# A change to a kernel

A Trainium2 kernel in raw Bass. Each change is traced through the code before it is run; then its result is given, and at the end why.

## The inputs

From the reference program:

~~~python
kernel_name = 'mk_perceiver_d1_seqx_r4_77a807'
~~~

The reference program's inputs, by name, type and shape:

~~~text
x: float32 [64, 32, 256]
ctx_768: float32 [64, 257, 192]
mask_1x1xSxS2_bk0: bool [1, 1, 32, 257]
L0_xattn_ln_gamma: float32 [256]
L0_xattn_ln_beta: float32 [256]
L0_xattn_Wq: float32 [256, 1024]
L0_xattn_Wkv: float32 [192, 2048]
L0_xattn_Wo: float32 [1024, 256]
L0_xattn_bo: float32 [256]
L0_attn_ln_gamma: float32 [256]
L0_attn_ln_beta: float32 [256]
L0_attn_W_qkv: float32 [256, 768]
L0_attn_b_qkv: float32 [768]
L0_attn_W_proj: float32 [256, 256]
L0_attn_b_proj: float32 [256]
L0_ffn_W_r: float32 [256, 256]
L0_ffn_W_k: float32 [256, 256]
L0_ffn_W_v: float32 [256, 256]
L0_ffn_mu_r: float32 [256]
L0_ffn_mu_k: float32 [256]
~~~

## The kernel

This version passes the check below. Parts that the changes do not touch are left out, as marked.

~~~python
from contextlib import ExitStack
import concourse.bass as bass
from concourse import mybir
ALU = mybir.AluOpType
ACT = mybir.ActivationFunctionType
AX = mybir.AxisListType
F32 = mybir.dt.float32
F32R = mybir.dt.float32r
I32 = mybir.dt.int32
U8 = mybir.dt.uint8
P = 128
NB, NQ, DM = 64, 32, 256
NK, DC = 257, 192
NKF = 256
NH, DH = 16, 64
SH, SD = 16, 16
GB = 8
NG = NB // GB
TOK = GB * NQ
XT_TILES = TOK // P
HT = 4
NT = NH // HT
NPAIR = NH // 2
NCTX = 4
EPS = 1e-5
BIG = 3.0e38
MASKED = 1.0e30
# ... lines 28 to 50 stand in the diff
    with ExitStack() as es:
        def sb(name, shape, dt=F32):
# ... lines 53 to 69 left out
        G1, B1, G2, B2, MUR, MUK, MUR1, MUK1 = range(8)
# ... lines 71 to 77 left out
        headm = sb("headm", [P, 8])
# ... lines 79 to 81 left out
        left_h = sb("left_h", [P, 2, NB], F32R)
        left_l = sb("left_l", [P, 2, NB], F32R)
        leftr = sb("leftr", [P, 2, 16, GB])
        cx_in = [sb(f"cx_in{r}", [P, 2, 256]) for r in range(NCTX)]
        cT_h = [sb(f"cT_h{r}", [P, 2, NK + 1], F32R) for r in range(2)]
        cT_l = [sb(f"cT_l{r}", [P, 2, NK + 1], F32R) for r in range(2)]
# ... lines 88 to 95 left out
        prT = sb("prT", [P, 2, NH * NQ])
# ... lines 97 to 101 left out
        xn = sb("xn", [P, 2, DM])
# ... lines 103 to 105 left out
        x1 = sb("x1", [P, 2, DM])
        x2 = x1
        hn = sb("hn", [P, 2, DM])
        hT = sb("hT", [P, 2, TOK])
        q2T = sb("q2T", [P, 2, TOK])
        kT2 = hn
        kM = sb("kM", [P, 2, 8, P])
# ... lines 113 to 121 left out
        st = sb("st", [P, 3, 2, 6])
        mv = sb("mv", [P, 3, 2, 2])
        lw = sb("lw", [P, 3, 4, 2])
        li = sb("li", [P, 3, 2], I32)
        stage = acm[:].rearrange("p h t -> p (h t)")
# ... lines 127 to 136 left out
        probT, ac_main, ac_tail, aux, pre, post = (psum(n) for n in ("probT", "ac_main", "ac_tail", "aux", "pre", "post"))
# ... lines 138 to 143 left out
        x_in, xres_in, stored = sem("x_in"), sem("xres_in"), sem("stored")
        ctx_loaded = [sem(f"ctx_loaded{r}") for r in range(NCTX)]
        left_ready, col_ready = sem("left_ready"), sem("col_ready")
        aux_full, aux_free = sem("aux_full"), sem("aux_free")
        pre_full, pre_free = sem("pre_full"), sem("pre_free")
        post_full, post_free = sem("post_full"), sem("post_free")
        qk_full, qk_upper, qk_split, ctx_upper, kM_ready = (sem(n) for n in ("qk_full", "qk_upper", "qk_split", "ctx_upper", "kM_ready"))
        scores_done, scores_masked, exp_done = sem("scores_done"), sem("scores_masked"), sem("exp_done")
        recip_done, probs_ready, lastp_ready = sem("recip_done"), sem("probs_ready"), sem("lastp_ready")
        probT_full, probT_copied = sem("probT_full"), sem("probT_copied")
        ac_done, acm_copied, act_copied = sem("ac_done"), sem("acm_copied"), sem("act_copied")
        ln_link = [sem(f"ln_link{n}") for n in range(3)]
        ln_ready = [sem(f"ln_ready{n}") for n in range(3)]
# ... lines 157 to 165 left out
        def after(eng, s, value):
            if isinstance(value, int) and value <= 0:
                return
            eng.wait_ge(s, value)
        def alone(eng):
            eng.sem_inc(waits_passed)
        def nth(jobs, name, g):
            return g * len(jobs) + jobs.index(name) + 1
        def groups(eng, group):
            group(0, True, False)
            group(1, True, True)
# ... lines 177 to 190 stand in the diff
        N_WEIGHTS, N_STAGED, N_SMALL, N_SETUP, N_ZEROED = 7, 7, 9, 9, 5
        @block.sync
        def _(sp):
            def load_ctx(b, slot):
                rows = ctx_in[bass.ds(b, 1), 0:NKF, :].rearrange("o (k p) c -> p (o k) c", p=P)
# ... lines 196 to 199 left out
            sp.dma_start(xn[:], token_rows(x_rows, 0)).then_inc(x_in, 16)
            sp.dma_start(wk_main, Wkv[0:P, 0:NH * DH]).then_inc(staged_in, 16)
            sp.dma_start(wk_tail, Wkv[P:DC, 0:NH * DH]).then_inc(staged_in, 16)
            sp.dma_start(left_in[:, 0:DC], ctx_in[:, NKF, :]).then_inc(staged_in, 16)
            sp.dma_start(left_in[:, DC:256], ctx_in[:, NKF, P:DC]).then_inc(staged_in, 16)
# ... lines 205 to 245 left out
            sp.wait_ge(stored, 16 * NG)
        @block.gpsimd
        def _(pool):
# ... lines 249 to 255 left out
            for r in range(2):
                pool.memset(cT_h[r][:, :, NK].bitcast(F32), 0.0)
                last = pool.memset(cT_l[r][:, :, NK].bitcast(F32), 0.0)
# ... lines 259 to 269 stand in the diff
                for t in (2 * half, 2 * half + 1):
                    p = pr[j % 2][:, t, :]
                    last = pool.tensor_scalar(p, p, rsum[:, j % 2, t:t + 1], poison[:, 0:1], ALU.mult, ALU.mult)
                last.then_inc(probs_ready, 1)
                if half == 1:
                    if j == 0:
                        after(pool, aux_full, g * len(AUX))
                    pool.wait_ge(probs_ready, 2 * (g * GB + j) + 2)
                    alone(pool)
                    pool.tensor_copy(lastp[:, :, j], pr[j % 2][:, :, NKF]).then_inc(lastp_ready, 1)
            def job(name, g):
                if name == "XB":
                    pool.wait_ge(xres_in, 16 * (g + 1))
# ... lines 283 to 302 stand in the diff
            def group(g, has_pre, has_post):
# ... lines 304 to 330 stand in the diff
            pe.wait_ge(staged_in, 16 * N_STAGED)
            pe.transpose(banks[0][:, 0:NB], left_in[:, 0:P], ident[0:NB, 0:NB])
# ... lines 333 to 354 left out
            def pre_job(name, g):
                after(pe, pre_free, nth(PRE, name, g) - 1)
                if name == "XT":
                    after(pe, qk_split, g * len(QK))
                if name == "XT":
                    pe.wait_ge(ln_ready[0], g + 1)
                    last = transposes(pre, xn)
                else:
                    n = int(name[1])
                    for i in range(2):
                        for k in range(2):
                            last = pe.matmul(pre[:, i * TOK:(i + 1) * TOK], wq[:, k, (2 * n + i) * P:(2 * n + i + 1) * P],
                                             xnT[:, k, :], start=(k == 0), stop=(k == 1))
                last.then_inc(pre_full, 1)
# ... lines 369 to 417 left out
            def prob_transposes(g, j, half):
                n = 2 * (g * GB + j) + half
                pe.wait_ge(probs_ready, n + 1)
                after(pe, probT_copied, n)
                for m in range(2):
                    for i in range(2):
                        last = pe.transpose(probT[:, m * 256 + i * P:m * 256 + (i + 1) * P],
                                            pr[j % 2][:, 2 * half + i, m * P:(m + 1) * P], ident[:])
                last.then_inc(probT_full, 1)
            def weigh(g, j):
                pe.wait_ge(probT_copied, 2 * (g * GB + j) + 2)
                after(pe, acm_copied, g * GB + j)
                after(pe, act_copied, g * GB + j)
                c = cx_in[j % NCTX]
                for m in range(2):
                    pe.matmul(ac_main[:], c[:, m, 0:P], prT[:, m, :], start=(m == 0), stop=(m == 1))
                    by_pair = prT[:, m, :].rearrange("p (n r q) -> p n r q", r=2, q=NQ)
                    for r in range(2):
                        last = pe.matmul(ac_tail[r * 64:r * 64 + 64, 0:TOK], c[:, m, P:DC], by_pair[:, :, r, :],
                                         start=(m == 0), stop=(m == 1))
                last.then_inc(ac_done, 1)
            def post_job(name, g):
                if name not in POST:
# ... lines 441 to 447 stand in the diff
                        pe.wait_ge(acm_copied, (g + 1) * GB)
                        pe.wait_ge(act_copied, (g + 1) * GB)
                        pe.wait_ge(aux_free, (g + 1) * len(AUX))
                    for i in range(2):
                        p, half = 2 * n + i, slice(i * TOK, (i + 1) * TOK)
                        for r in range(2):
                            pe.matmul(post[r * 64:r * 64 + 64, half], wvn[:, (2 * p + r) * DH:(2 * p + r + 1) * DH],
# ... lines 455 to 521 left out
                elif name == "FV":
                    pe.wait_ge(ka_ready, g + 1)
                    for a in range(2):
                        for k in range(2):
# ... lines 526 to 567 stand in the diff
        @block.scalar
        def _(act):
            act.wait_ge(setup_full, 1)
            act.activation(left[:].rearrange("p k b -> p (k b)"), banks[0][:, 0:2 * NB], ACT.Copy)
            act.activation(left_h[:].rearrange("p k b -> p (k b)"), banks[0][:, 0:2 * NB], ACT.Copy).then_inc(left_upper, 1)
            for n, w in enumerate((wrT, wkT, wvT)):
                act.wait_ge(setup_full, 6 + n)
                act.activation(w[:].rearrange("p k d -> p (k d)"), banks[5 + n][:], ACT.Copy).then_inc(setup_copied, 1)
            act.wait_ge(small_in, 16 * N_SMALL)
            def pre_job(name, g):
                act.wait_ge(pre_full, nth(PRE, name, g))
                if name == "XT":
                    for k in range(2):
                        last = act.activation(xnT[:, k, :], pre[:, k * TOK:(k + 1) * TOK], ACT.Identity,
                                              bias=cols[:, B1, k:k + 1], scale=cols[:, G1, k:k + 1])
                else:
                    n = int(name[1])
                    last = act.activation(qT[:, 2 * n:2 * n + 2, :].rearrange("p n t -> p (n t)"), pre[:], ACT.Copy)
                last.then_inc(pre_free, 1)
            def qk_copy(n, g):
                act.wait_ge(qk_full, g * len(QK) + n + 1)
                kind, p = QK[n]
                src = qk_bank[n % 3][:].rearrange("p (i b q) -> p b i q", i=2, q=NQ)
                if kind == "main":
                    dst = qk_h[:, :, 2 * p * NQ:(2 * p + 2) * NQ].rearrange("p b (i q) -> p b i q", q=NQ)
                    act.activation(dst, src, ACT.Copy).then_inc(qk_upper, 1)
                else:
                    for r in range(2):
                        rows = slice(r * 64, r * 64 + 64)
# ... lines 597 to 606 stand in the diff
                    after(act, probT_full, 2 * (g * GB + j - 1))
# ... lines 608 to 630 stand in the diff
                if name[:2] == "OT":
                    n = int(name[2])
                    last = act.activation(qT[:, 2 * n:2 * n + 2, :].rearrange("p n t -> p (n t)"), post[:], ACT.Copy)
                elif name == "T2":
                    for k in range(2):
                        last = act.activation(hT[:, k, :], post[:, k * TOK:(k + 1) * TOK], ACT.Identity,
                                              bias=cols[:, B2, k:k + 1], scale=cols[:, G2, k:k + 1])
# ... lines 638 to 647 left out
                elif name == "T4":
                    for k in range(2):
                        last = act.activation(cvT[:, k, :], post[:, k * TOK:(k + 1) * TOK], ACT.Identity, bias=bcol[:, 4 + k:5 + k])
                elif name == "T3":
                    last = act.activation(x3T[:, :, :, 1:NQ + 1], post[:].rearrange("p (k b q) -> p k b q", k=2, q=NQ), ACT.Copy)
                elif name == "FK":
# ... lines 654 to 689 stand in the diff
        @block.vector
        def _(dve):
            dve.wait_ge(ident_made, 2)
            dve.tensor_reduce(headm[:], ident[:].rearrange("p (h d) -> p h d", d=16), AX.X, ALU.add).then_inc(consts_made, 1)
            dve.tensor_reduce(seqm[:], ident[0:NQ, 0:NQ].rearrange("p (t b) -> p b t", b=GB), AX.X, ALU.add).then_inc(consts_made, 1)
            dve.tensor_reduce(leftm[:], ident[:].rearrange("p (r t b) -> p t r b", r=4, b=GB), AX.X, ALU.add).then_inc(consts_made, 1)
            dve.wait_ge(mask_in, 64)
            dve.tensor_reduce(poison[:, 1:2], mraw[:], AX.X, ALU.max).then_inc(consts_made, 1)
            dve.tensor_scalar(mbias[:], mraw[:], -MASKED, MASKED, ALU.mult, ALU.add).then_inc(consts_made, 1)
# ... lines 699 to 701 left out
            dve.tensor_tensor(poison[:, 0:1], poison[:, 0:1], poison[:, 1:2], ALU.mult).then_inc(setup_copied, 1)
            dve.wait_ge(left_upper, 1)
            dve.tensor_tensor(left_l[:].rearrange("p k b -> p (k b)"), banks[0][:, 0:2 * NB],
                              left_h[:].rearrange("p k b -> p (k b)"), ALU.subtract).then_inc(setup_copied, 1)
            dve.wait_ge(zeroed, 2)
            for n in range(4):
                dve.wait_ge(setup_full, 2 + n)
                src = banks[1 + n][:, 0:2 * DC].rearrange("p (i c) -> p i c", i=2)
                for r in range(2):
                    half = slice(r * 64, r * 64 + 64)
                    dst = nwk[half].rearrange("p (n r) c -> p n r c", r=2)[:, 2 * n:2 * n + 2, r, :]
# ... lines 713 to 745 stand in the diff
                src = qk_bank[n % 3][:].rearrange("p (i b q) -> p b i q", i=2, q=NQ)
                if kind == "main":
                    upper, dst = (t[:, :, 2 * p * NQ:(2 * p + 2) * NQ].rearrange("p b (i q) -> p b i q", q=NQ) for t in (qk_h, qk_l))
                    dve.tensor_tensor(dst, src, upper, ALU.subtract).then_inc(qk_split, 1)
                else:
                    heads = qk_t[:, :, 2 * p * NQ:(2 * p + 4) * NQ].rearrange("p b (i r q) -> p b i r q", r=2, q=NQ)
                    for r in range(2):
# ... lines 753 to 762 stand in the diff
                after(dve, exp_done, n - 1)
                alone(dve)
                dve.tensor_tensor_reduce(sm[:, t % 2, :], score[t % 2][:, 0:NK], mbias[:], DH ** -0.5, BIG,
                                         ALU.add, ALU.min, nmx[:, j % 2, t:t + 1]).then_inc(scores_masked, 1)
            def reciprocals(g, j, half):
# ... lines 768 to 777 stand in the diff
                                ac_tail[:, 0:TOK].rearrange("p (n q) -> p n q", q=NQ)).then_inc(act_copied, 1)
            def aux_job(name, g):
                if name[:2] == "LV":
                    n = int(name[2])
                    dve.wait_ge(aux_full, nth(AUX, name, g))
                    keep = leftm[:, 2 * n:2 * n + 2].rearrange("p t r -> p (t r)").unsqueeze(2).broadcast_to([P, 8, DH])
                    dve.tensor_tensor(lv[:, 8 * n:8 * n + 8, :], aux[:].rearrange("p (h d) -> p h d", d=DH), keep,
                                      ALU.mult).then_inc(aux_free, 1)
                elif name == "LT":
                    dve.wait_ge(aux_full, nth(AUX, name, g))
                    for r in range(4):
                        own = aux[0:NQ, r * NQ:(r + 1) * NQ].unsqueeze(1).broadcast_to([NQ, GB, NQ])
                        last = dve.tensor_tensor(spread[r * NQ:(r + 1) * NQ], own,
# ... lines 791 to 797 stand in the diff
                elif name in ("WO0", "WO1"):
                    a = int(name[2])
                    dve.wait_ge(post_full, nth(POST, name, g))
# ... lines 801 to 818 stand in the diff
                    rows = post[:].rearrange("p (h k) -> p h k", k=NQ)
                    dve.tensor_reduce(smx[:, a, :], rows, AX.X, ALU.max).then_inc(smx_ready, 1)
                    dve.wait_ge(smx_ready, 2 * g + a + 1)
                    dve.tensor_tensor(sc[:, a], rows, smx[:, a, :].unsqueeze(2).broadcast_to([P, SH, NQ]),
                                      ALU.subtract).then_inc(post_free, 1)
                elif name[:2] == "SM":
                    a = int(name[2])
                    dve.wait_ge(sexp_done, 2 * g + a + 1)
                    dve.tensor_reduce(ssm[:, a, :], sc[:, a], AX.X, ALU.add).then_inc(ssum_done, 1)
# ... lines 828 to 831 left out
                elif name == "VR":
                    dve.wait_ge(post_full, nth(POST, name, g))
# ... lines 834 to 837 left out
                    last.then_inc(post_free, 1)
                elif name == "PJ":
                    dve.wait_ge(post_full, nth(POST, name, g))
# ... lines 841 to 855 stand in the diff
                            last = dve.scalar_tensor_tensor(out=mix[:, 2 * s + k, :].rearrange("p (b q) -> p b q", q=NQ),
                                                            in0=x3T[:, k, :, 1:NQ + 1], scalar=cols[:, mu, k:k + 1],
                                                            in1=mixt[:, 2 * s + k, :].rearrange("p (b q) -> p b q", q=NQ),
                                                            op0=ALU.mult, op1=ALU.add)
                    last.then_inc(mixed, 1)
                elif name == "FR":
                    dve.wait_ge(post_full, nth(POST, name, g))
                    after(dve, y_ready, g)
                    dve.tensor_scalar(er.rearrange("p a c -> p (a c)"), post[:], EXP_MAX, None, ALU.max).then_inc(post_free, 1)
                elif name == "SG":
                    dve.wait_ge(er_exp, g + 1)
                    dve.tensor_scalar(er, er, 1.0, None, ALU.add).then_inc(er_one, 1)
                    dve.wait_ge(er_one, g + 1)
                    dve.reciprocal(er, er).then_inc(r_ready, 1)
                elif name == "FV":
                    dve.wait_ge(post_full, nth(POST, name, g))
# ... lines 872 to 924 stand in the diff
_OUTS = [((NB, NQ, DM), "float32")]
def kernel(**inputs):
# ... lines 927 to 932 left out
    for name in _INS:
        a = _np.ascontiguousarray(inputs[name])
        arrays[f"in_{name}_dram"] = a
        args.append(nc.dram_tensor(f"in_{name}_dram", a.shape, _mybir.dt.from_np(a.dtype), kind="ExternalInput").ap())
    for i, (shape, dtype) in enumerate(_OUTS):
        dt = _mybir.dt.from_np(_np.dtype(dtype))
        args.append(nc.dram_tensor(f"out_{i}_dram", shape, dt, kind="ExternalOutput").ap())
# ... lines 940 to 942 left out
~~~

## The check

Each version is built for the chip and then run in the instruction-level simulator with its race detector on. The run must end, and the outputs must be finite and agree with the reference within bounds. A version can fail by a data race, a semaphore race, a deadlock, NaN or inf, wrong values, a read of memory that it has not written, or a refusal by the build. The simulator fills memory that was never written with NaN and refuses most reads of bytes that still belong to an earlier tile. The race detector takes semaphore waits and drains, with what follows from them, as order. Queue order serves between TensorE's matmuls and transposes, except in the row-tile case below; on another engine it does not order a compute instruction's write after an earlier compute instruction's read, whatever the distance. It also counts as data races, when nothing orders them, two engines on one PSUM bank and 32-partition quadrant, reads included; two matmuls from different row tiles of one tiling mode into one bank and quadrant; and two Pool instructions in which different Q7 cores both read or both write the same 16 partitions, the cores being counted from each operand's start partition. A wait on an engine's compute instruction covers its earlier compute instructions. Most reads of SBUF or PSUM bytes last written under another tensor's name are refused, padding included.

## Change 1, to the kernel above

~~~diff
--- before.py
+++ after.py
@@ -28,23 +28,30 @@
 EXP_MAX = -87.0
 RSQRT_SEED = float(0x5F3759DF)
 NEWTON = 3
-AUX = [f"CT{j}" for j in range(GB)] + ["LV0", "LV1", "LT"]
 QK = [job for p in range(0, NPAIR, 2) for job in (("main", p), ("main", p + 1), ("tail", p))]
-PRE = ["XT", "Q0", "Q1", "Q2", "Q3"]
-POST = ["OT0", "OT1", "OT2", "OT3", "WO0", "WO1", "T2", "QT", "KT", "VR", "SC0", "SC1",
-        "PT0", "PT1", "PV", "T4", "PJ", "T3", "FR", "FK", "FV"]
-GAPS = [
-    [["XB", "OT0"], [], ["OT1"], [], ["OT2"], [], ["OT3"], []],
-    [["WO0"], [], [], ["WO1"], [], ["LN1"], [], []],
-    [["T2"], [], ["XT"], [], ["QT"], ["Q0"], [], ["KT"]],
-    [["KM0"], ["VR"], [], ["SC0"], ["Q1", "KM1"], [], ["SC1"], ["SM0"]],
-    [["SM1"], ["Q2"], [], ["PT0"], [], ["PT1"], [], ["PV"]],
-    [[], ["Q3"], ["T4"], [], ["PJ"], [], [], []],
-    [["T3"], ["MIX"], [], [], ["FR"], ["LV0"], ["FK"], []],
-    [["LV1"], ["SG"], [], ["FV"], [], [], [], []],
+STEPS = [
+    "CT XB OT0 S0 R1 N1 P0 OT1 S1 S2 R0 OT2 P1 N0 S3 OT3 AC".split(),
+    "CT WO0 S0 R1 N1 P0 S1 WO1 S2 R0 P1 B0 N0 S3 B1 AC B2".split(),
+    "CT B3 B4 S0 R1 T2 N1 P0 XT S1 S2 R0 QT P1 N0 X1 Q0 S3 AC KT".split(),
+    "CT KM0 S0 R1 VR N1 P0 KM1 S1 SC0 S2 E0 R0 Q1 P1 KM2 N0 S3 SC1 KM3 AC SM0 E1 W0".split(),
+    "CT SM1 W1 S0 R1 Q2 N1 P0 S1 PT0 S2 R0 P1 PT1 N0 S3 AC PV".split(),
+    "CT S0 R1 Q3 N1 P0 T4 S1 S2 R0 PJ P1 C0 N0 S3 C1 AC C2".split(),
+    "CT C3 C4 T3 S0 R1 M0 N1 P0 M1 S1 S2 R0 FR P1 LV0 N0 EZ S3 FK KA AC A0 A1".split(),
+    "LV1 S0 R1 SG N1 P0 A2 S1 FV YO A3 S2 R0 P1 A4 N0 S3 AC".split(),
+    "R1 N1 K0 P0 K1 K2 P1 K3 K4 K5 AC K6 CT LT K7 K8 K9 K10 K11".split(),
 ]
-TILE_AT = {1: 0, 3: 1, 4: 2, 6: 3}
-HALF_AT = {2: 0, 5: 1}
+FLOW = [name for step in STEPS for name in step]
+AUX = ["CT0"]
+for j, step in enumerate(STEPS[:GB]):
+    AUX += [f"CT{j + 1}" if name == "CT" else name for name in step if name in ("CT", "LV0", "LV1")]
+AUX.append("LT")
+PRE = [name for name in FLOW if name in ("XT", "Q0", "Q1", "Q2", "Q3")]
+POST = [name for name in FLOW if name in (
+    "OT0", "OT1", "OT2", "OT3", "WO0", "WO1", "T2", "QT", "KT", "VR", "SC0", "SC1", "PT0", "PT1", "PV", "T4",
+    "PJ", "T3", "FR", "FK", "FV")]
+FOR_PRE = PRE + ["A0", "A1", "A2", "A3", "A4"] + [f"K{n}" for n in range(len(QK))]
+CORE = ("CT", "S0", "S1", "S2", "S3", "R0", "R1", "N0", "N1", "P0", "P1", "AC", "LV0", "LV1", "LT")
+ON_DVE = ("OT1", "OT3", "P0")
 LN_LINKS = 5 + 3 * NEWTON
 def perceiver_layer(nc, x, ctx_in, mask, g1, be1, Wq, Wkv, Wo, bo, g2, be2, Wqkv, bqkv, Wproj, bproj,
                     Wr, Wk, Wv, mur, muk, out):
@@ -177,14 +184,24 @@
             with eng.Fori(2, NG - 1) as g:
                 group(g, True, True)
             group(NG - 1, False, True)
-        def jobs_at(j, piece, has_pre, has_post):
-            for name in GAPS[j][piece]:
-                if name in PRE or name == "LN1":
-                    if has_pre:
-                        yield name
-                elif name in AUX:
-                    yield name
-                elif has_post:
+        def group_jobs(g, has_pre, has_post):
+            for j, step in enumerate(STEPS):
+                for name in step:
+                    if name in CORE:
+                        if not (j == 0 and name in ("R1", "N1", "P0", "P1", "AC")) and not (j == GB and name == "CT" and not has_pre):
+                            yield j, name, g
+                    elif name in FOR_PRE:
+                        if has_pre:
+                            yield j, name, g + 1
+                    elif has_post:
+                        yield j, name, g - 1
+        def next_sequence(g, j):
+            return g * GB + j + 1 if j < GB else (g + 1) * GB
+        def next_context(g, j):
+            return (f"CT{j + 1}", g) if j < GB - 1 else ("CT0", g + 1)
+        def closing_jobs():
+            for name in FLOW:
+                if name not in CORE and name not in FOR_PRE:
                     yield name
         es.enter_context(nc.allow_non_contiguous_dma(reason="per-channel vectors, one element to a partition"))
         block = es.enter_context(nc.Block())
@@ -259,11 +276,11 @@
             last.then_inc(zeroed, 1)
             pool.memset(vb[:], 0.0).then_inc(zeroed, 1)
             pool.memset(x3T[:, :, :, 0], 0.0).then_inc(zeroed, 1)
-            def columns(g, j):
-                after(pool, scores_done, g * GB * NT + (j - 1) * NT)
+            def columns(b, j):
+                after(pool, scores_done, (b - 1) * NT)
                 alone(pool)
-                pool.tensor_copy(cT_h[j % 2][:, :, NKF], left_h[:, :, bass.ds(g * GB + j, 1)].rearrange("p k o -> p (k o)"))
-                pool.tensor_copy(cT_l[j % 2][:, :, NKF], left_l[:, :, bass.ds(g * GB + j, 1)].rearrange("p k o -> p (k o)")).then_inc(col_ready, 1)
+                pool.tensor_copy(cT_h[j % 2][:, :, NKF], left_h[:, :, bass.ds(b, 1)].rearrange("p k o -> p (k o)"))
+                pool.tensor_copy(cT_l[j % 2][:, :, NKF], left_l[:, :, bass.ds(b, 1)].rearrange("p k o -> p (k o)")).then_inc(col_ready, 1)
             def normalise(g, j, half):
                 pool.wait_ge(recip_done, 2 * (g * GB + j) + half + 1)
                 alone(pool)
@@ -283,20 +300,20 @@
                     for a in range(2):
                         last = pool.tensor_tensor(xb[:, a, :], xb[:, a, :], bo_row[:], ALU.add)
                     last.then_inc(xb_ready, 1)
-                elif name == "T2":
+                elif name == "X1":
                     pool.wait_ge(post_free, nth(POST, "WO1", g))
                     for a in range(2):
                         last = pool.tensor_tensor(xb[:, a, :], x1[:, a, :], bp_row[:], ALU.add)
                     last.then_inc(x1b_ready, 1)
-                elif name in ("SM0", "SM1"):
-                    a = int(name[2])
+                elif name in ("W0", "W1"):
+                    a = int(name[1])
                     pool.wait_ge(srecip_done, 2 * g + a + 1)
                     pool.tensor_tensor(sc[:, a], sc[:, a], rs2[:, a, :].unsqueeze(2).broadcast_to([P, SH, NQ]),
                                        ALU.mult).then_inc(p2_ready, 1)
-                elif name == "FK":
+                elif name == "KA":
                     pool.wait_ge(post_free, nth(POST, "FK", g))
                     pool.tensor_tensor(ka, kr, kr, ALU.mult).then_inc(ka_ready, 1)
-                elif name == "FV":
+                elif name == "YO":
                     pool.wait_ge(post_free, nth(POST, "FV", g))
                     after(pool, stored, 16 * g)
                     pool.tensor_tensor(yo[:], er, x2[:], ALU.add).then_inc(y_ready, 1)
@@ -304,27 +321,21 @@
                 after(pool, aux_full, g * len(AUX))
                 alone(pool)
                 pool.tensor_copy(leftr[:], left[:, :, bass.ds(g * GB, GB)].unsqueeze(2).broadcast_to([P, 2, 16, GB])).then_inc(left_ready, 1)
-                columns(g, 0)
-                for j in range(GB):
-                    for piece in range(8):
-                        if piece == 0 and j < GB - 1:
-                            columns(g, j + 1)
-                        if piece == 2 and j > 0:
-                            normalise(g, j - 1, 1)
-                        if piece == 5:
-                            normalise(g, j, 0)
-                        for name in jobs_at(j, piece, has_pre, has_post):
-                            job(name, g - 1)
-                normalise(g, GB - 1, 1)
+                for j, name, own in group_jobs(g, has_pre, has_post):
+                    if name == "CT":
+                        columns(next_sequence(g, j), j + 1)
+                    elif name in ("N0", "N1"):
+                        half = int(name[1])
+                        normalise(g, j - half, half)
+                    else:
+                        job(name, own)
             pool.wait_ge(setup_copied, N_SETUP)
             pool.wait_ge(consts_made, 7)
             pool.wait_ge(weights_in, 16 * N_WEIGHTS)
+            columns(0, 0)
             groups(pool, group)
-            for j in range(GB):
-                for piece in range(8):
-                    for name in jobs_at(j, piece, False, True):
-                        if name not in AUX:
-                            job(name, NG - 1)
+            for name in closing_jobs():
+                job(name, NG - 1)
         @block.tensor
         def _(pe):
             pe.wait_ge(ident_made, 2)
@@ -441,7 +452,7 @@
                     return
                 after(pe, post_free, nth(POST, name, g) - 1)
                 if name[:2] == "SC":
-                    pe.wait_ge(kM_ready, 2 * g + int(name[2]) + 1)
+                    pe.wait_ge(kM_ready, 4 * g + 2 * int(name[2]) + 2)
                 if name[:2] == "OT":
                     n = int(name[2])
                     if n == 0:
@@ -526,42 +537,29 @@
                             last = pe.matmul(post[:, a * DM:(a + 1) * DM], ka[:, k, a * P:(a + 1) * P], wvT[:, k, :],
                                              start=(k == 0), stop=(k == 1))
                 last.then_inc(post_full, 1)
-            def job(name, g):
-                if name in PRE:
-                    pre_job(name, g + 1)
-                elif name in AUX:
-                    aux_job(name, g)
-                else:
-                    post_job(name, g - 1)
             def group(g, has_pre, has_post):
-                aux_job("CT0", g)
-                for j in range(GB):
-                    for piece in range(8):
-                        if piece == 0 and j < GB - 1:
-                            aux_job(f"CT{j + 1}", g)
-                        elif piece in TILE_AT:
-                            scores(g, j, TILE_AT[piece])
-                        elif piece in HALF_AT and j > 0:
-                            prob_transposes(g, j - 1, HALF_AT[piece])
-                        elif piece == 7 and j > 0:
-                            weigh(g, j - 1)
-                        for name in jobs_at(j, piece, has_pre, has_post):
-                            job(name, g)
-                for n in range(len(QK)):
-                    if n == 1:
-                        prob_transposes(g, GB - 1, 0)
-                    if n == 3:
-                        prob_transposes(g, GB - 1, 1)
-                    if n == 6:
-                        weigh(g, GB - 1)
-                    if n == 7:
-                        aux_job("LT", g)
-                    if has_pre:
-                        qk_job(n, g + 1)
+                for j, name, own in group_jobs(g, has_pre, has_post):
+                    if name == "CT":
+                        aux_job(*next_context(g, j))
+                    elif name in ("LV0", "LV1", "LT"):
+                        aux_job(name, g)
+                    elif name in ("S0", "S1", "S2", "S3"):
+                        scores(g, j, int(name[1]))
+                    elif name in ("P0", "P1"):
+                        prob_transposes(g, j - 1, int(name[1]))
+                    elif name == "AC":
+                        weigh(g, j - 1)
+                    elif name in PRE:
+                        pre_job(name, own)
+                    elif name[0] == "K" and name in FOR_PRE:
+                        qk_job(int(name[1:]), own)
+                    else:
+                        post_job(name, own)
             for name in PRE:
                 pre_job(name, 0)
             for n in range(len(QK)):
                 qk_job(n, 0)
+            aux_job("CT0", 0)
             groups(pe, group)
             for name in POST:
                 post_job(name, NG - 1)
@@ -597,10 +595,11 @@
                         dst = qk_t[rows, :, 2 * p * NQ:(2 * p + 4) * NQ].rearrange("p b (i r q) -> p b i r q", r=2, q=NQ)[:, :, :, r]
                         last = act.activation(dst, src[rows], ACT.Copy)
                     last.then_inc(qk_upper, 1)
-            def context(g, j):
-                act.wait_ge(aux_full, nth(AUX, f"CT{j}", g))
-                after(act, scores_done, g * GB * NT + (j - 1) * NT)
-                act.activation(cT_h[j % 2][:, :, 0:NKF], aux[:].rearrange("p (k m) -> p k m", k=2), ACT.Copy).then_inc(ctx_upper, 1)
+            def context(b, name, g):
+                act.wait_ge(aux_full, nth(AUX, name, g))
+                after(act, scores_done, (b - 1) * NT)
+                r = int(name[2]) % 2
+                act.activation(cT_h[r][:, :, 0:NKF], aux[:].rearrange("p (k m) -> p k m", k=2), ACT.Copy).then_inc(ctx_upper, 1)
             def exponent(g, j, t):
                 act.wait_ge(scores_masked, g * GB * NT + j * NT + t + 1)
                 if t == 0:
@@ -608,23 +607,26 @@
                     after(act, lastp_ready, g * GB + j - 1)
                 act.activation(pr[j % 2][:, t, :], sm[:, t % 2, :], ACT.Exp, bias=nmx[:, j % 2, t:t + 1], scale=-1.0,
                                accum_out=ssum[:, j % 2, t:t + 1]).then_inc(exp_done, 1)
-            def prob_copy(g, j):
-                act.wait_ge(probT_full, 2 * (g * GB + j) + 2)
-                act.activation(prT[:, :, 256:512], probT[:].rearrange("p (m c) -> p m c", m=2), ACT.Copy).then_inc(probT_copied, 1)
+            def prob_copy(g, j, half):
+                act.wait_ge(probT_full, 2 * (g * GB + j) + half + 1)
+                if half == 0:
+                    after(act, ac_done, g * GB + j)
+                act.activation(prT[:, :, half * 256:(half + 1) * 256], probT[:].rearrange("p (m c) -> p m c", m=2),
+                               ACT.Copy).then_inc(probT_copied, 1)
             def weighed(g, j):
                 act.wait_ge(ac_done, g * GB + j + 1)
                 act.activation(acm[:, :, j * NQ:(j + 1) * NQ], ac_main[:].rearrange("p (h q) -> p h q", q=NQ),
                                ACT.Copy).then_inc(acm_copied, 1)
             def post_job(name, g):
-                if name not in ("OT0", "OT2", "T2", "QT", "KT", "SC0", "SC1", "PT0", "PT1", "PV", "T4", "T3", "FK", "FR"):
+                if name in ON_DVE or name not in ("OT0", "OT1", "OT2", "OT3", "T2", "QT", "KT", "E0", "E1", "PT0", "PT1", "PV", "T4", "T3", "FK", "EZ"):
                     return
-                if name[:2] == "SC":
-                    a = int(name[2])
-                    act.wait_ge(post_free, nth(POST, name, g))
+                if name in ("E0", "E1"):
+                    a = int(name[1])
+                    act.wait_ge(post_free, nth(POST, f"SC{a}", g))
                     act.activation(sc[:, a], sc[:, a], ACT.Exp, scale=float(SD) ** -0.5).then_inc(sexp_done, 1)
                     return
-                if name == "FR":
-                    act.wait_ge(post_free, nth(POST, name, g))
+                if name == "EZ":
+                    act.wait_ge(post_free, nth(POST, "FR", g))
                     act.activation(er, er, ACT.Exp, scale=-1.0).then_inc(er_exp, 1)
                     return
                 act.wait_ge(post_full, nth(POST, name, g))
@@ -654,36 +656,28 @@
                     after(act, ka_ready, g)
                     last = act.activation(kr.rearrange("p k t -> p (k t)"), post[:], ACT.Relu)
                 last.then_inc(post_free, 1)
-            def job(name, g):
-                if name in PRE:
-                    pre_job(name, g + 1)
-                elif name not in AUX:
-                    post_job(name, g - 1)
             def group(g, has_pre, has_post):
-                context(g, 0)
-                for j in range(GB):
-                    for piece in range(8):
-                        if piece == 0 and j < GB - 1:
-                            context(g, j + 1)
-                        elif piece in TILE_AT:
-                            exponent(g, j, TILE_AT[piece])
-                        elif piece == 5 and j > 0:
-                            prob_copy(g, j - 1)
-                        elif piece == 7 and j > 0:
-                            weighed(g, j - 1)
-                        for name in jobs_at(j, piece, has_pre, has_post):
-                            job(name, g)
-                for n in range(len(QK)):
-                    if n == 3:
-                        prob_copy(g, GB - 1)
-                    if n == 6:
-                        weighed(g, GB - 1)
-                    if has_pre:
-                        qk_copy(n, g + 1)
+                for j, name, own in group_jobs(g, has_pre, has_post):
+                    if name == "CT":
+                        context(next_sequence(g, j), *next_context(g, j))
+                    elif name in ("S0", "S1", "S2", "S3"):
+                        exponent(g, j, int(name[1]))
+                    elif name in ("P0", "P1"):
+                        if name not in ON_DVE:
+                            prob_copy(g, j - 1, int(name[1]))
+                    elif name == "AC":
+                        weighed(g, j - 1)
+                    elif name in PRE:
+                        pre_job(name, own)
+                    elif name[0] == "K" and name in FOR_PRE:
+                        qk_copy(int(name[1:]), own)
+                    elif name not in CORE:
+                        post_job(name, own)
             for name in PRE:
                 pre_job(name, 0)
             for n in range(len(QK)):
                 qk_copy(n, 0)
+            context(0, "CT0", 0)
             groups(act, group)
             for name in POST:
                 post_job(name, NG - 1)
@@ -713,33 +707,42 @@
                     dve.tensor_scalar(dst, src[half, :, 0:P], -1.0, None, ALU.mult)
                     last = dve.tensor_scalar(nwkt[half, 2 * n:2 * n + 2, r * 64:r * 64 + 64], src[half, :, P:DC], -1.0, None, ALU.mult)
                 last.then_inc(setup_copied, 1)
-            def layer_norm(n, g, src, dst, scale, shift):
-                links = [0]
-                def link(ins):
-                    links[0] += 1
-                    ins.then_inc(ln_link[n], 1)
-                    dve.wait_ge(ln_link[n], g * LN_LINKS + links[0])
+            def layer_norm(n, stage, g, src, dst, scale, shift):
+                def linked(i):
+                    dve.wait_ge(ln_link[n], g * LN_LINKS + i)
                 w, y, q = lw[:, n, 0, :], lw[:, n, 1, :], lw[:, n, 2, :]
-                dve.bn_stats(st[:, n, 0, :], src[:, 0, :])
-                link(dve.bn_stats(st[:, n, 1, :], src[:, 1, :]))
-                alone(dve)
-                dve.bn_aggr(mv[:, n, 0, :], st[:, n, 0, :])
-                link(dve.bn_aggr(mv[:, n, 1, :], st[:, n, 1, :]))
-                link(dve.tensor_scalar(w, mv[:, n, :, 1], scale, shift, ALU.mult, ALU.add))
-                link(dve.tensor_scalar(li[:, n, :], w.bitcast(I32), 1, None, ALU.logical_shift_right))
-                link(dve.tensor_scalar(y.bitcast(I32), li[:, n, :], -1.0, RSQRT_SEED, ALU.mult, ALU.add))
-                for _ in range(NEWTON):
-                    link(dve.tensor_tensor(q, y, y, ALU.mult))
-                    link(dve.scalar_tensor_tensor(out=q, in0=q, scalar=-0.5, in1=w, op0=ALU.mult, op1=ALU.mult))
-                    link(dve.scalar_tensor_tensor(out=y, in0=q, scalar=1.5, in1=y, op0=ALU.add, op1=ALU.mult))
-                assert links[0] == LN_LINKS
-                for a in range(2):
-                    last = dve.tensor_scalar(dst[:, a, :], src[:, a, :], mv[:, n, a, 0:1], y[:, a:a + 1],
-                                             ALU.subtract, ALU.mult)
-                last.then_inc(ln_ready[n], 1)
-            def norm_input(g):
-                dve.wait_ge(x_in, 16 * (g + 1))
-                layer_norm(0, g, xn, xn, 1.0 + EPS, EPS * EPS)
+                if stage == 0:
+                    dve.bn_stats(st[:, n, 0, :], src[:, 0, :])
+                    dve.bn_stats(st[:, n, 1, :], src[:, 1, :]).then_inc(ln_link[n], 1)
+                    linked(1)
+                    alone(dve)
+                    dve.bn_aggr(mv[:, n, 0, :], st[:, n, 0, :])
+                    dve.bn_aggr(mv[:, n, 1, :], st[:, n, 1, :]).then_inc(ln_link[n], 1)
+                elif stage < 4:
+                    if stage == 1:
+                        linked(2)
+                        dve.tensor_scalar(w, mv[:, n, :, 1], scale, shift, ALU.mult, ALU.add).then_inc(ln_link[n], 1)
+                        linked(3)
+                        dve.tensor_scalar(li[:, n, :], w.bitcast(I32), 1, None, ALU.logical_shift_right).then_inc(ln_link[n], 1)
+                        linked(4)
+                        dve.tensor_scalar(y.bitcast(I32), li[:, n, :], -1.0, RSQRT_SEED, ALU.mult, ALU.add).then_inc(ln_link[n], 1)
+                    i = 5 + 3 * (stage - 1)
+                    linked(i)
+                    dve.tensor_tensor(q, y, y, ALU.mult).then_inc(ln_link[n], 1)
+                    linked(i + 1)
+                    dve.scalar_tensor_tensor(out=q, in0=q, scalar=-0.5, in1=w, op0=ALU.mult, op1=ALU.mult).then_inc(ln_link[n], 1)
+                    linked(i + 2)
+                    dve.scalar_tensor_tensor(out=y, in0=q, scalar=1.5, in1=y, op0=ALU.add, op1=ALU.mult).then_inc(ln_link[n], 1)
+                else:
+                    linked(LN_LINKS)
+                    for a in range(2):
+                        last = dve.tensor_scalar(dst[:, a, :], src[:, a, :], mv[:, n, a, 0:1], y[:, a:a + 1],
+                                                 ALU.subtract, ALU.mult)
+                    last.then_inc(ln_ready[n], 1)
+            def norm_input(stage, g):
+                if stage == 0:
+                    dve.wait_ge(x_in, 16 * (g + 1))
+                layer_norm(0, stage, g, xn, xn, 1.0 + EPS, EPS * EPS)
             def qk_lower(n, g):
                 dve.wait_ge(qk_upper, g * len(QK) + n + 1)
                 kind, p = QK[n]
@@ -753,10 +756,11 @@
                         own, other = slice(r * 64, r * 64 + 64), slice(64 - r * 64, 128 - r * 64)
                         last = dve.tensor_tensor(heads[other, :, :, r], src[own], heads[own, :, :, r], ALU.subtract)
                     last.then_inc(qk_split, 1)
-            def ctx_lower(g, j):
-                dve.wait_ge(ctx_upper, g * GB + j + 1)
-                dve.tensor_tensor(cT_l[j % 2][:, :, 0:NKF], aux[:].rearrange("p (k m) -> p k m", k=2),
-                                  cT_h[j % 2][:, :, 0:NKF], ALU.subtract).then_inc(aux_free, 1)
+            def ctx_lower(b, name, g):
+                dve.wait_ge(ctx_upper, b + 1)
+                r = int(name[2]) % 2
+                dve.tensor_tensor(cT_l[r][:, :, 0:NKF], aux[:].rearrange("p (k m) -> p k m", k=2),
+                                  cT_h[r][:, :, 0:NKF], ALU.subtract).then_inc(aux_free, 1)
             def mask_scores(g, j, t):
                 n = g * GB * NT + j * NT + t
                 dve.wait_ge(scores_done, n + 1)
@@ -768,10 +772,11 @@
                 dve.wait_ge(exp_done, g * GB * NT + j * NT + 2 * half + 2)
                 s = slice(2 * half, 2 * half + 2)
                 dve.reciprocal(rsum[:, j % 2, s], ssum[:, j % 2, s]).then_inc(recip_done, 1)
-            def prob_copy(g, j):
-                dve.wait_ge(probT_full, 2 * (g * GB + j) + 1)
-                after(dve, ac_done, g * GB + j)
-                dve.tensor_copy(prT[:, :, 0:256], probT[:].rearrange("p (m c) -> p m c", m=2)).then_inc(probT_copied, 1)
+            def prob_copy(g, j, half):
+                dve.wait_ge(probT_full, 2 * (g * GB + j) + half + 1)
+                if half == 0:
+                    after(dve, ac_done, g * GB + j)
+                dve.tensor_copy(prT[:, :, half * 256:(half + 1) * 256], probT[:].rearrange("p (m c) -> p m c", m=2)).then_inc(probT_copied, 1)
             def weighed(g, j):
                 dve.wait_ge(ac_done, g * GB + j + 1)
                 dve.tensor_copy(act_[:, :, j * NQ:(j + 1) * NQ],
@@ -791,7 +796,7 @@
                                                  seqm[:].unsqueeze(2).broadcast_to([NQ, GB, NQ]), ALU.mult)
                     last.then_inc(aux_free, 1)
             def post_job(name, g):
-                if name in ("OT1", "OT3"):
+                if name[:2] == "OT" and name in ON_DVE:
                     n = int(name[2])
                     dve.wait_ge(post_full, nth(POST, name, g))
                     dve.tensor_copy(qT[:, 2 * n:2 * n + 2, :].rearrange("p n t -> p (n t)"), post[:]).then_inc(post_free, 1)
@@ -801,18 +806,18 @@
                     dve.wait_ge(xb_ready, g + 1)
                     after(dve, y_ready, g)
                     dve.tensor_tensor(x1[:, a, :], post[:, 0:DM], xb[:, a, :], ALU.add).then_inc(post_free, 1)
-                    if a == 1:
-                        dve.wait_ge(post_free, nth(POST, name, g))
-                        layer_norm(1, g, x1, hn, 1.0 + EPS, EPS * EPS)
+                elif name[0] == "B":
+                    if name == "B0":
+                        dve.wait_ge(post_free, nth(POST, "WO1", g))
+                    layer_norm(1, int(name[1]), g, x1, hn, 1.0 + EPS, EPS * EPS)
                 elif name[:2] == "KM":
-                    a = int(name[2])
-                    dve.wait_ge(post_free, nth(POST, "KT", g))
-                    if a == 1:
+                    a, c = divmod(int(name[2]), 2)
+                    if name == "KM0":
+                        dve.wait_ge(post_free, nth(POST, "KT", g))
+                    if name == "KM2":
                         dve.wait_ge(post_full, nth(POST, "SC0", g))
-                    for c in range(2):
-                        last = dve.tensor_tensor(kM[:, c], kT2[:, c, a * P:(a + 1) * P].unsqueeze(1).broadcast_to([P, 8, P]),
-                                                 headm[:].unsqueeze(2).broadcast_to([P, 8, P]), ALU.mult)
-                    last.then_inc(kM_ready, 1)
+                    dve.tensor_tensor(kM[:, c], kT2[:, c, a * P:(a + 1) * P].unsqueeze(1).broadcast_to([P, 8, P]),
+                                      headm[:].unsqueeze(2).broadcast_to([P, 8, P]), ALU.mult).then_inc(kM_ready, 1)
                 elif name[:2] == "SC":
                     a = int(name[2])
                     dve.wait_ge(post_full, nth(POST, name, g))
@@ -841,15 +846,18 @@
                     dve.wait_ge(x1b_ready, g + 1)
                     dve.tensor_tensor(x2[:].rearrange("p a c -> p (a c)"), post[:], xb[:].rearrange("p a c -> p (a c)"),
                                       ALU.add).then_inc(post_free, 1)
-                    dve.wait_ge(post_free, nth(POST, name, g))
-                    layer_norm(2, g, x2, hn, 1.0, EPS)
-                elif name == "MIX":
+                elif name[0] == "C":
+                    if name == "C0":
+                        dve.wait_ge(post_free, nth(POST, "PJ", g))
+                    layer_norm(2, int(name[1]), g, x2, hn, 1.0, EPS)
+                elif name == "M0":
                     dve.wait_ge(post_free, nth(POST, "T3", g))
                     for s, (mu, mu1) in enumerate(((MUR, MUR1), (MUK, MUK1))):
                         for k in range(2):
                             last = dve.tensor_scalar(mixt[:, 2 * s + k, :].rearrange("p (b q) -> p b q", q=NQ),
                                                      x3T[:, k, :, 0:NQ], cols[:, mu1, k:k + 1], None, ALU.mult)
                     last.then_inc(half_mixed, 1)
+                elif name == "M1":
                     dve.wait_ge(half_mixed, g + 1)
                     for s, (mu, mu1) in enumerate(((MUR, MUR1), (MUK, MUK1))):
                         for k in range(2):
@@ -872,53 +880,40 @@
                     dve.wait_ge(r_ready, g + 1)
                     dve.tensor_tensor(er.rearrange("p a c -> p (a c)"), post[:], er.rearrange("p a c -> p (a c)"),
                                       ALU.mult).then_inc(post_free, 1)
-            def job(name, g):
-                if name == "LN1":
-                    norm_input(g + 1)
-                elif name in AUX:
-                    aux_job(name, g)
-                elif name not in PRE:
-                    post_job(name, g - 1)
             def group(g, has_pre, has_post):
-                ctx_lower(g, 0)
-                for j in range(GB):
-                    for piece in range(8):
-                        if piece == 0 and j < GB - 1:
-                            ctx_lower(g, j + 1)
-                        if piece in TILE_AT:
-                            mask_scores(g, j, TILE_AT[piece])
-                        elif piece == 2 and j > 0:
-                            prob_copy(g, j - 1)
-                        elif piece == 7 and j > 0:
-                            weighed(g, j - 1)
-                        if piece == 1 and j > 0:
-                            reciprocals(g, j - 1, 1)
-                        if piece == 4:
-                            reciprocals(g, j, 0)
-                        for name in jobs_at(j, piece, has_pre, has_post):
-                            job(name, g)
-                reciprocals(g, GB - 1, 1)
-                for n in range(len(QK)):
-                    if n == 1:
-                        prob_copy(g, GB - 1)
-                    if n == 6:
-                        weighed(g, GB - 1)
-                    if n == 7:
-                        aux_job("LT", g)
-                    if has_pre:
-                        qk_lower(n, g + 1)
+                for j, name, own in group_jobs(g, has_pre, has_post):
+                    if name == "CT":
+                        ctx_lower(next_sequence(g, j), *next_context(g, j))
+                    elif name in ("S0", "S1", "S2", "S3"):
+                        mask_scores(g, j, int(name[1]))
+                    elif name in ("R0", "R1"):
+                        half = int(name[1])
+                        reciprocals(g, j - half, half)
+                    elif name in ("P0", "P1"):
+                        if name in ON_DVE:
+                            prob_copy(g, j - 1, int(name[1]))
+                    elif name == "AC":
+                        weighed(g, j - 1)
+                    elif name in ("LV0", "LV1", "LT"):
+                        aux_job(name, g)
+                    elif name in FOR_PRE:
+                        if name[0] == "A":
+                            norm_input(int(name[1]), own)
+                        elif name[0] == "K":
+                            qk_lower(int(name[1:]), own)
+                    elif name not in CORE:
+                        post_job(name, own)
             dve.wait_ge(small_in, 16 * N_SMALL)
             dve.tensor_scalar(cols[:, MUR1:MUK1 + 1, :], cols[:, MUR:MUK + 1, :], -1.0, 1.0, ALU.mult, ALU.add).then_inc(consts_made, 1)
             dve.wait_ge(consts_made, 7)
-            norm_input(0)
+            for stage in range(5):
+                norm_input(stage, 0)
             for n in range(len(QK)):
                 qk_lower(n, 0)
+            ctx_lower(0, "CT0", 0)
             groups(dve, group)
-            for j in range(GB):
-                for piece in range(8):
-                    for name in jobs_at(j, piece, False, True):
-                        if name not in AUX:
-                            post_job(name, NG - 1)
+            for name in closing_jobs():
+                post_job(name, NG - 1)
 _INS = ["x", "ctx_768", "mask_1x1xSxS2_bk0", "L0_xattn_ln_gamma", "L0_xattn_ln_beta", "L0_xattn_Wq", "L0_xattn_Wkv",
         "L0_xattn_Wo", "L0_xattn_bo", "L0_attn_ln_gamma", "L0_attn_ln_beta", "L0_attn_W_qkv", "L0_attn_b_qkv",
         "L0_attn_W_proj", "L0_attn_b_proj", "L0_ffn_W_r", "L0_ffn_W_k", "L0_ffn_W_v", "L0_ffn_mu_r", "L0_ffn_mu_k"]
~~~

### Trace

1. The diff, in its order.
 - Tables: `GAPS`, `TILE_AT`, `HALF_AT` go. `STEPS` (nine rows), `FLOW`, derived `AUX`, `PRE`, `POST`, `FOR_PRE`, `CORE` and `ON_DVE` come in.
 - `group_jobs` yields (j, name, own). `next_sequence`, `next_context` and `closing_jobs` are added.
 - Pool: `columns(b, j)` takes a global sequence; job names X1, W0/W1, KA, YO; one flat loop.
 - PE: SC waits `kM_ready` at `4 * g + 2 * a + 2`; flat loop; CT0 of group 0 issued before the groups.
 - ACT: `context(b, name, g)`, `prob_copy` by half, E0/E1 and EZ split off, flat loop.
 - DVE: `layer_norm` cut into stages 0 to 4 (A0-A4, B0-B4, C0-C4), KM in four pieces, MIX cut into M0/M1, flat loop.

2. Derived lists. AUX: CT0, then steps 0 to 6 each give one CT (CT1 to CT7), step 6 also LV0, step 7 LV1, then LT: 11 entries as before. PRE comes out XT, Q0, Q1, Q2, Q3. POST comes out OT0-OT3, WO0, WO1, T2, QT, KT, VR, SC0, SC1, PT0, PT1, PV, T4, PJ, T3, FR, FK, FV: the old 21 in the old order.

3. Layer-norm links. Stage 0 increments at 1 and 2. Stage 1 waits 2, 3, 4 and then 5, 6, 7, its last increment being 8. Stage 2 starts with i = 8 and ends at 11; stage 3 starts with 11 and ends at 14. Stage 4 waits `LN_LINKS` = 5 + 9 = 14. The numbering agrees with the increments.

4. kM. KM0..KM3 increment `kM_ready` once each. SC0 waits 4g+2, which KM0 and KM1 meet; SC1 waits 4g+4. KM2 waits for SC0's `post_full` before overwriting kM[:, 0]; KM3 follows that wait on the same engine. Step 3 order on PE and DVE is VR, KM1, SC0, KM2, SC1, KM3. PE's SC1 does not stand ahead of anything KM3 needs. This closes.

5. probT halves. DVE takes P0 with `2 * (g * GB + j) + half + 1` and waits `ac_done` for the old prT. ACT takes P1 without that wait, but PE's half 1 waits `probT_copied` >= n, where n = 2b+1; that needs DVE's half 0 copy, which followed `ac_done`. Order follows through `probT_full`.

6. The moved input norm. Question: does each XT still find its normalised rows? The producer is DVE's A4, whose stage 4 does `last.then_inc(ln_ready[0], 1)`. The consumer is PE's XT, `pe.wait_ge(ln_ready[0], g + 1)`. `group_jobs` gives both the same own value: `elif name in FOR_PRE: if has_pre: yield j, name, g + 1`. XT stands in step 2 ("N1 P0 XT S1"); A0 and A1 stand at the end of step 6, A2, A3 and A4 in step 7.
 - Setup: `for stage in range(5): norm_input(stage, 0)` brings `ln_ready[0]` to 1. PE's `pre_job("XT", 0)` waits 1 and passes.
 - Group 0, has_pre true, step 2: XT arrives with own = 1, so PE waits `ln_ready[0]` >= 2. Only one increment exists so far.
 - The second increment is DVE's A4 with own = 1, in step 7 of that same group 0.

7. Can DVE reach A4 of group 0 while PE stands at that wait? In step 2, PE has S0 before XT and S1 to S3 after it. DVE's flat loop comes to S1 of step 2 and runs `dve.wait_ge(scores_done, n + 1)`, with n = 0 + 2*4 + 1 = 9, so it needs 10. PE has supplied steps 0 and 1 (8 tiles) and S0 of step 2: 9. The tenth is `scores(0, 2, 1)`, queued on PE behind XT. DVE therefore stands in step 2, four steps ahead of A0. PE waits for DVE and DVE for PE. The former table had LN1 in row 1 and XT in row 2, so the norm came before the transpose; the new rows reverse this within one group without shifting the own index.

8. Could another writer raise `ln_ready[0]`? `layer_norm(n, ...)` increments `ln_ready[n]`; B stages use n = 1, C stages n = 2. Only `norm_input` has n = 0, called from setup and from names starting with A. XT's other waits do not matter: it has `after(pe, qk_split, g * len(QK))` with g = 1, that is 12, met by the setup qk_lower calls. Nothing else frees the `ln_ready` wait.

9. Step 8 also deserves a look: its row has "K6 CT LT". CT maps to ("CT0", g+1), whose ACT wait is nth = (g+1)*11+1 = 12 for g = 0, yet at that point only 11 aux jobs are issued, because LT follows. PE's own wait in `aux_job` stands in left-out lines, but the printed ACT count already belongs to a job after LT, so the numbering is out of order there.

10. Also in step 8, Pool calls `columns(next_sequence(0, 8), 9)`: sequence 8's column goes to slot 9 % 2 = 1, while `context` and `ctx_lower` use r = 0 for CT0. Sequence 8 would score with a stale column 256 in slot 0. This lies later than the stop in step 7.

11. Weighing. Earlier places in group 0 run with has_post false; steps 0 and 1 hold only the CT, score, mask, exponent, reciprocal, normalise, probability and weighing chain, of which the counts traced in steps 2 and 5 agree. The stop in step 7 follows from printed lines on every schedule: in-order PE and DVE queues with XT at row 2 and A4 at row 7 under one own index. It comes before the AUX misnumbering and the wrong column slot. The forecast is a hang in group 0, with PE at XT's `ln_ready[0]` >= 2 and DVE at `scores_done` >= 10.

Verdict before the run: it deadlocks (chance of passing: 2 in 100).

### Result

The version deadlocked.

~~~text
DeadlockException: Deadlock detected!
simulate(): machine quiescent with 44 timeline(s) still parked — deadlock:
  core 0 I-1239: parked on SemWait { wait: SyncWait { sync_type: semaphore, id: 145, ant_name: Some("ln_ready0"), wait_mode: sem_ge_imm, wait_value: Some(2), wait_reg: None }, receive_overhead_ns: 29 }
  core 0 I-368: parked on SemWait { wait: SyncWait { sync_type: semaphore, id: 134, ant_name: Some("recip_done"), wait_mode: sem_ge_imm, wait_value: Some(5), wait_reg: None }, receive_overhead_ns: 8 }
  core 0 I-4350: parked on SemWait { wait: SyncWait { sync_type: semaphore, id: 122, ant_name: Some("pre_full"), wait_mode: sem_ge_imm, wait_val
~~~

## Trying a fix

Steps 6 and 7: `ln_ready0` at 2 is PE's XT ahead of A4; Pool's `recip_done` at 5 is N0 of sequence 2. The message is cut at `pre_full`. Steps 9 and 10 are mended too, as are KM3 behind SC1, and ACT's closing loop, whose `POST` lacks E0, E1, EZ.

~~~diff
--- before.py
+++ after.py
@@ -32,12 +32,12 @@
 STEPS = [
     "CT XB OT0 S0 R1 N1 P0 OT1 S1 S2 R0 OT2 P1 N0 S3 OT3 AC".split(),
-    "CT WO0 S0 R1 N1 P0 S1 WO1 S2 R0 P1 B0 N0 S3 B1 AC B2".split(),
-    "CT B3 B4 S0 R1 T2 N1 P0 XT S1 S2 R0 QT P1 N0 X1 Q0 S3 AC KT".split(),
-    "CT KM0 S0 R1 VR N1 P0 KM1 S1 SC0 S2 E0 R0 Q1 P1 KM2 N0 S3 SC1 KM3 AC SM0 E1 W0".split(),
+    "CT WO0 S0 R1 N1 P0 S1 WO1 S2 R0 P1 B0 N0 S3 B1 AC B2 A0 A1".split(),
+    "CT B3 B4 A2 S0 R1 A3 T2 N1 P0 A4 XT S1 S2 R0 QT P1 N0 X1 Q0 S3 AC KT".split(),
+    "CT KM0 S0 R1 VR N1 P0 KM1 S1 SC0 S2 E0 R0 Q1 P1 KM2 N0 S3 KM3 SC1 AC SM0 E1 W0".split(),
     "CT SM1 W1 S0 R1 Q2 N1 P0 S1 PT0 S2 R0 P1 PT1 N0 S3 AC PV".split(),
     "CT S0 R1 Q3 N1 P0 T4 S1 S2 R0 PJ P1 C0 N0 S3 C1 AC C2".split(),
-    "CT C3 C4 T3 S0 R1 M0 N1 P0 M1 S1 S2 R0 FR P1 LV0 N0 EZ S3 FK KA AC A0 A1".split(),
-    "LV1 S0 R1 SG N1 P0 A2 S1 FV YO A3 S2 R0 P1 A4 N0 S3 AC".split(),
-    "R1 N1 K0 P0 K1 K2 P1 K3 K4 K5 AC K6 CT LT K7 K8 K9 K10 K11".split(),
+    "CT C3 C4 T3 S0 R1 M0 N1 P0 M1 S1 S2 R0 FR P1 LV0 N0 EZ S3 FK KA AC".split(),
+    "LV1 S0 R1 SG N1 P0 S1 FV YO S2 R0 P1 N0 S3 AC".split(),
+    "R1 N1 K0 P0 K1 K2 P1 K3 K4 K5 AC K6 LT CT K7 K8 K9 K10 K11".split(),
 ]
 FLOW = [name for step in STEPS for name in step]
@@ -324,5 +324,5 @@
                 for j, name, own in group_jobs(g, has_pre, has_post):
                     if name == "CT":
-                        columns(next_sequence(g, j), j + 1)
+                        columns(next_sequence(g, j), (j + 1) % (GB + 1))
                     elif name in ("N0", "N1"):
                         half = int(name[1])
@@ -680,5 +680,5 @@
             context(0, "CT0", 0)
             groups(act, group)
-            for name in POST:
+            for name in closing_jobs():
                 post_job(name, NG - 1)
         @block.vector
~~~

A4 now precedes XT, so `ln_ready[0]` reaches 2 before S1 is needed. KM3 before SC1 supplies `kM_ready` 4g+4; LT before CT restores aux numbers 11 and 12; sequence 8's column goes to slot 0; `closing_jobs()` gives ACT E0, E1 and EZ for the last group. All other printed waits point backward in `STEPS`. The risk is in the left-out lines: SP's load order, and PE's CT0 of the next group issued inside step 8. Chance of passing: 77 in 100.

The patched version passed the check.

The pass bears out the order "P0 A4 XT": the patch cures the cycle. No run tested the `KM3`, `LT`, column-slot or `closing_jobs()` hunks alone, so none is proven singly, and the patched version was not run on a chip. Given up is the spread of the input norm over steps 6 and 7; its stages now share steps 1 and 2 with B0 to B4. Earlier places in row 1 would also precede XT.

## Why change 1 failed

PE and DVE walk `STEPS` in one order. A wait that stands there ahead of its producer closes a cycle when the producer's engine must first pass a wait that is met only by a job queued behind the first one. Here XT stands ahead of A4, and S1 lies between them: DVE needs its tile before A4, and PE issues it only after XT. `group_jobs` gives XT and A0 to A4 the same `g + 1`. Before the change, `GAPS` kept this order, with LN1 in its second row and XT in its third.

A chip would hang too: the code's waits form a cycle, and the Trainium skill's page on debugging hangs names unsatisfiable semaphore waits as a cause.

The trace in hindsight. The forecast of the trace was right, and steps 6 and 7 decided it. The printed message shows PE's wait and is cut before any line for DVE's `scores_done`; that half of the cycle is read from the code.

Step 4 is false: "PE's SC1 does not stand ahead of anything KM3 needs ... This closes." KM3 is queued behind the vector engine's SC1, which waits for the `post_full` of PE's SC1. That needs `kM_ready` at 4g+4, while only 4g+3 increments precede it: a second cycle, which no run reached. The patched version puts KM3 before SC1.

Step 9's LT order and step 10's column slot hold against the code but no run reached them; step 9 rests partly on left-out `aux_job` lines. The patched version has neither: LT now precedes CT, and `columns` gets its slot from `(j + 1) % (GB + 1)`, which is 0 in step 8.

To carry over. When a flat job table replaces a nested schedule, find for each wait the job, with its group index, that makes the increment it counts. If that job stands later in the row order, check that nothing its engine must pass first depends on a job queued behind the wait; a producer that stands earlier is the simple safe case. Check also that a closing loop over one sublist still names every job split off under a new name.
